# A change to a kernel

A Trainium2 kernel in raw Bass. Each change is traced through the code before it is run; then its result is given, and at the end why.

## The inputs

From the reference program:

~~~python
kernel_name = 'mk_decoder_preln_d1_seqx_r2_4a93a6'
~~~

The reference program's inputs, by name, type and shape:

~~~text
x: float32 [2, 1024, 512]
ctx_1024: float32 [2, 2048, 512]
mask_BxSxS2_if1: int32 [2, 1024, 2048]
L0_attn_Wq: float32 [1024, 512]
L0_attn_Wk: float32 [1024, 512]
L0_attn_Wv: float32 [1024, 512]
L0_attn_Wo: float32 [512, 1024]
L0_attn_bo: float32 [512]
L0_attn_q_scale: float32 [16, 1, 64]
L0_attn_k_scale: float32 [16, 1, 64]
L0_xattn_w_q: float32 [512, 512]
L0_xattn_w_k: float32 [512, 512]
L0_xattn_w_v: float32 [512, 512]
L0_xattn_w_o: float32 [512, 512]
L0_ffn_Win: float32 [512, 64]
L0_ffn_bin_: float32 [64]
L0_ffn_W1: float32 [64, 16]
L0_ffn_b1: float32 [64, 16]
L0_ffn_W2: float32 [64, 16]
L0_ffn_b2: float32 [64]
L0_ffn_Wout: float32 [64, 512]
L0_ffn_bout: float32 [512]
~~~

## The kernel

This version passes the check below. Parts that the changes do not touch are left out, as marked.

~~~python
from contextlib import ExitStack
import concourse.bass as bass
from concourse import mybir
P = 128
B, N, D = 2, 1024, 512
L = 2048
H, DH = 16, 64
DK = 32
INNER = H * DH
T = B * N
M, HID = 64, 16
LN_EPS = 1e-5
# ... lines 13 to 48 left out
def decoder_layer(nc, x, ctxT, mask, wqkv, wo_xwqT, bo, qk_scale, xwkvT, xwoT,
                  win, bin_, w1, b1, w2, b2, wout, bout, out):
    top = ExitStack()
    with top:
# ... lines 53 to 66 left out
        ident = top.enter_context(nc.sbuf_tensor("ident", [P, P], F32))
# ... lines 68 to 83 left out
        def parts(stack, name, chunks):
            return [stack.enter_context(nc.sbuf_tensor(f"{name}_{k}", [P, chunks, D], F32R)) for k in ("hi", "lo")]
# ... lines 86 to 92 left out
        ffn_tiles = [top.enter_context(nc.sbuf_tensor(name, shape, F32)) for name, shape in (
# ... lines 94 to 110 left out
        output_projection(nc, sem, "e", attn2T_dram, sum2_dram, rsum2_dram, xwo, None,
                          x1_dram, None, ident, ffn=(ffn_tiles, s_ffn, out))
def self_attention(nc, sem, x, wqkv, qk_scale, attnT_dram, sum1_dram, ident, ones, ones_block, s_const,
                   scratch, flags, flag):
    with ExitStack() as outer:
# ... lines 116 to 138 left out
        with ExitStack() as ctx:
# ... lines 140 to 157 left out
            s_xn, s_tr, s_hi, s_lo = sem("ln_xn"), sem("ln_tr"), sem("ln_hi"), sem("ln_lo")
# ... lines 159 to 187 left out
            def _(dve):
                def low(n):
                    dve.wait_ge(s_hi, n + 1)
                    dve.tensor_tensor(xnT_lo[:, :, n * P:(n + 1) * P],
                                      tp[:, n % NB, :].rearrange("p (c t) -> p c t", c=DC),
                                      xnT_hi[:, :, n * P:(n + 1) * P].bitcast(F32), ALU.subtract).then_inc(s_lo, 1)
# ... lines 194 to 204 left out
                for i in range(4):
# ... lines 206 to 208 left out
                    for n in range(4 * i, 4 * i + 4):
                        if n >= NB:
                            dve.wait_ge(s_tr, n - NB + 1)
                        dve.tensor_scalar(xn[:, n % NB, :], xt[:, n, :], mv[:, n, 0:1], rstd[:, n:n + 1],
                                          ALU.subtract, ALU.mult).then_inc(s_xn, 1)
# ... lines 214 to 217 left out
                dve.tensor_tensor(prod[:], both_scales[:, :, 0], both_scales[:, :, 1], ALU.mult).then_inc(s_prod, 1)
                dve.wait_ge(s_prod, 1)
                dve.tensor_tensor(prod2[:], prod[:], prod[:], ALU.mult).then_inc(s_prod, 1)
# ... lines 221 to 228 left out
            def _(pe):
                pe.wait_ge(s_const, CONSTS)
                for n in range(tiles):
                    pe.wait_ge(s_xn, n + 1)
                    if n >= NB:
                        pe.wait_ge(s_lo, n - NB + 1)
# ... lines 235 to 238 left out
            def _(act):
                act.wait_ge(s_const, CONSTS)
                act.activation(ones_block[:], blocks[:], ACT.Copy)
                for n in range(tiles):
# ... lines 243 to 245 left out
                    act.activation(xnT_hi[:, :, n * P:(n + 1) * P],
                                   tp[:, n % NB, :].rearrange("p (c t) -> p c t", c=DC), ACT.Copy).then_inc(s_hi, 1)
        with ExitStack() as inner:
# ... lines 249 to 275 left out
            s_hi = sem("a_hi")
            s_lo = sem("a_lo")
# ... lines 278 to 289 left out
            def _(sp):
                def duplicate(v, par, k):
                    cols = slice(k * HALF, (k + 1) * HALF)
                    sp.wait_ge(s_hi, 8 * v + 4 * k + 4)
                    sp.wait_ge(s_lo, 8 * v + 4 * k + 4)
# ... lines 295 to 345 left out
            def _(pe):
                def project(v, par, p, b, t, first=False):
                    m = m_ps[t % 2]
                    if t in (0, 1):
# ... lines 350 to 352 left out
                        if not first:
                            pe.wait_ge(s_lo, 8 * v)
# ... lines 355 to 360 left out
                    else:
                        pe.wait_ge(s_lo, 8 * v + 4)
# ... lines 363 to 376 left out
                def scores(u, par, j, first=False):
                    if j == 0:
                        pe.wait_ge(s_hi, 8 * u + 8)
                        pe.wait_ge(s_lo, 8 * u + 8)
# ... lines 381 to 402 left out
                def sums(u, par):
                    pe.wait_ge(s_acc, 14 * (u + 1))
                    if isinstance(u, int) and u >= 2 * PAIRS - 2:
                        pe.wait_ge(s_lo, 8 * 2 * PAIRS)
# ... lines 407 to 455 left out
            def _(act):
# ... lines 457 to 463 left out
                def high(v, par, p, k):
                    cols = slice(k * HALF, (k + 1) * HALF)
                    for i, st in enumerate((q_st, kh_st)):
                        act.wait_ge(s_tr, 4 * v + 2 * k + i + 1)
                        for h in range(2):
                            rows = slice(64 * h, 64 * h + 64)
                            act.activation(st[par][h][rows, cols], m_ps[i][rows, :], ACT.Copy,
                                           scale=scales[rows, i:i + 1]).then_inc(s_hi, 1)
# ... lines 472 to 488 left out
                def body(p, first, last):
                    for b in range(2):
# ... lines 491 to 494 left out
                        for j in range(1, TT):
                            exps(u, b, j, f0)
                            if nxt:
# ... lines 498 to 507 left out
                                if j == 6 and b == 0 and not last:
                                    act.wait_ge(s_proj, 8 * (u + 2))
                                    act.wait_ge(s_lo, 8 * (u + 2))
# ... lines 511 to 532 left out
            def _(dve):
# ... lines 534 to 539 left out
                def normalise(v, par, k):
# ... lines 541 to 545 left out
                    for t in range(2):
                        qk = qkv[par][:, 2 * k + t, 0:2 * P].rearrange("p (h d) -> p h d", d=DH)
                        last = dve.tensor_tensor(qk, qk,
                                                 rn[:, k % 2, 4 * t:4 * t + 4].unsqueeze(2).to_broadcast([P, 4, DH]),
                                                 ALU.mult)
                    last.then_inc(s_unit, 1)
                def low(v, par, p, k):
                    cols = slice(k * HALF, (k + 1) * HALF)
                    for i, (st, dst) in enumerate(((q_st, q_st), (kh_st, kl_st))):
                        for h in range(2):
                            rows = slice(64 * h, 64 * h + 64)
                            to = slice(64 - 64 * h, 128 - 64 * h) if i == 0 else rows
                            dve.wait_ge(s_hi, 8 * v + 4 * k + 2 * i + h + 1)
                            dve.scalar_tensor_tensor(out=dst[par][h][to, cols], in0=m_ps[i][rows, :],
                                                     scalar=scales[rows, i:i + 1],
                                                     in1=st[par][h][rows, cols].bitcast(F32),
                                                     op0=ALU.mult, op1=ALU.subtract).then_inc(s_lo, 1)
# ... lines 563 to 627 left out
def exact_inputs(nc, sem, xnT_hi, xnT_lo, wqkv, qk_scale, gq_dram, gk_dram, gv_dram, ident, flag):
    with ExitStack() as ctx:
# ... lines 630 to 695 left out
        def _(dve):
            taken = dve.value_load(flag, min_val=0, max_val=1)
            with dve.If(taken > 0):
                with dve.Fori(0, PAIRS) as p:
                    dve.wait_ge(s_whi, p + 1)
                    dve.tensor_tensor(w_lo[:], w_raw[:], w_hi[:].bitcast(F32), ALU.subtract).then_inc(s_wlo, 1)
                    with dve.Fori(0, B * TT) as t:
# ... lines 703 to 712 left out
                        dve.tensor_tensor(qk, qk, rn[:].unsqueeze(2).to_broadcast([P, 4, DH]), ALU.mult)\
# ... lines 714 to 732 left out
def exact_attention(nc, sem, tag, flag, G, HG, K, W, KT, scale, load_q, load_k, load_v, mask, store_o, store_sums, ones):
    with ExitStack() as ctx:
# ... lines 735 to 755 left out
        def s(name):
            return sem(tag + name)
# ... lines 758 to 768 left out
        def over_units(eng, work):
            for b in range(B):
                with eng.Fori(0, G) as g:
# ... lines 772 to 826 left out
        def _(dve):
            taken = dve.value_load(flag, min_val=0, max_val=1)
            with dve.If(taken > 0):
                def masked(step):
                    dve.wait_ge(s_sc, step + 1)
                    dve.tensor_scalar(logits[:], sc_ps[:], scale, None, ALU.mult).then_inc(s_v, 1)
# ... lines 833 to 837 left out
                    dve.tensor_scalar(penalty[:], keep[:], 1.0, 1e9, ALU.subtract, ALU.mult).then_inc(s_v, 1)
                    dve.tensor_tensor(kept[:], logits[:], keep[:], ALU.mult).then_inc(s_v, 1)
# ... lines 840 to 880 left out
def cross_flag(nc, ctx, sem, flag_data):
# ... lines 882 to 890 left out
    def vector(dve):
# ... lines 892 to 895 left out
        dve.tensor_tensor(prod[:], top_q[:], top_k[:], ALU.mult).then_inc(s_red, 1)
# ... lines 897 to 909 left out
def context_projections(nc, sem, ctxT, mask, xwkvT, k2_dram, v2_dram, ones_block, norm2_k, mask_min,
                        sum_dram, rsum_dram, ahead_dram, ahead):
    CH = L // HALF
    with ExitStack() as ctx:
# ... lines 914 to 925 left out
        CHUNKS = B * CH
        MP = mask_min.shape[1]
        mask_rows = mask.rearrange("b l t -> (b l t)").rearrange("(n i p v) -> i n p v", n=CHUNKS, i=MP, p=P)
        mask_sb = [sb(f"c_mask{i}", [P, B * L * N // (MP * CHUNKS * P)], mybir.dt.int32) for i in range(2)]
# ... lines 930 to 938 left out
        s_hi, s_lo = sem("c_hi"), sem("c_lo")
# ... lines 940 to 950 left out
        def _(sp):
# ... lines 952 to 965 left out
            with sp.Fori(0, CH) as jc:
                for b in range(B):
                    n = B * jc + b
                    sp.wait_ge(s_hi, n + 1)
                    sp.wait_ge(s_lo, n + 1)
# ... lines 971 to 978 left out
                    for g in range(GROUPS):
                        for i, part in enumerate((k_hi, k_lo)):
                            sp.dma_start(k2_dram[GROUPS * b + g, :, i, :, bass.ds(jc * HALF, HALF)],
                                         words(part[:, g, :])).then_inc(s_kst, 16)
# ... lines 983 to 992 left out
            for i in range(2):
                sp.wait_ge(s_mask[i], 16 * (MP // 2 * CHUNKS + 1))
            sp.wait_ge(s_rst, 16)
        @block.scalar
        def _(act):
# ... lines 998 to 1000 left out
            for i in range(2):
                act.wait_ge(s_w[i], 16)
                act.activation(w_hi[:, i], w_raw[:, i], ACT.Copy).then_inc(s_whi, 1)
                if i == 0:
                    act.wait_ge(s_raw[0], 16)
                    act.activation(c_hi[0][:], c_raw[0][:], ACT.Copy).then_inc(s_hi, 1)
            with act.Fori(0, CH) as jc:
                for b in range(B):
# ... lines 1009 to 1011 left out
                    act.activation(c_hi[1 - b][:], c_raw[1 - b][:], ACT.Copy).then_inc(s_hi, 1)
# ... lines 1013 to 1028 left out
        def _(dve):
# ... lines 1030 to 1034 left out
            for i in range(2):
                dve.wait_ge(s_whi, i + 1)
                dve.tensor_tensor(w_lo[:, i], w_raw[:, i], w_hi[:, i].bitcast(F32), ALU.subtract).then_inc(s_wlo, 1)
                if i == 0:
                    dve.wait_ge(s_hi, 1)
                    dve.tensor_tensor(c_lo[0][:], c_raw[0][:], c_hi[0][:].bitcast(F32), ALU.subtract).then_inc(s_lo, 1)
            dve.wait_ge(s_den, 16)
            dve.reciprocal(rden[:], den[:]).then_inc(s_rden, 1)
            with dve.Fori(0, CH) as jc:
                for b in range(B):
                    n = B * jc + b
                    dve.wait_ge(s_hi, n + 2)
                    dve.tensor_tensor(c_lo[1 - b][:], c_raw[1 - b][:], c_hi[1 - b][:].bitcast(F32),
                                      ALU.subtract).then_inc(s_lo, 1)
# ... lines 1049 to 1065 left out
        def _(pe):
# ... lines 1067 to 1069 left out
            with pe.Fori(0, CH) as jc:
                for b in range(B):
                    n = B * jc + b
                    pe.wait_ge(s_hi, n + 1)
                    pe.wait_ge(s_lo, n + 1)
# ... lines 1075 to 1267 left out
                                          ALU.add).then_inc(s_acc, 1)
                    else:
                        dve.wait_ge(s_acc, added(it, f, on_dve[on_dve.index(j) - 1], pair))
                        dve.tensor_tensor(acc[f][:, cols], acc[f][:, cols], probs[s % NP][:, cols],
                                          ALU.add).then_inc(s_acc, 1)
            def collect(it, f):
                dve.wait_ge(s_pv, STEPS * it + JT * (f + 1) + NP)
                dve.wait_ge(s_ost[f], 16 * (it + 1))
                dve.tensor_copy(o_sb[f][:], o_ps[:]).then_inc(s_osb, 1)
            def collect_sums(it, f):
                dve.wait_ge(s_den, NH * it + f + 1)
                dve.wait_ge(s_dst[f], 16 * (it + 1))
                dve.tensor_copy(den_sb[f][:], den_ps[:]).then_inc(s_dsb, 1)
            with dve.Fori(0, ITS) as it:
                for j in on_dve:
                    add(it, 0, j)
                collect(it, 0)
                add(it, 1, on_dve[0])
                collect_sums(it, 0)
                for j in on_dve[1:]:
                    add(it, 1, j)
                collect(it, 1)
                collect_sums(it, 1)
            dve.wait_ge(s_flag, 1)
def output_projection(nc, sem, tag, attn_dram, sum_dram, rsum_dram, w, bias, res_dram, keep_dram, ident, query=None, ffn=None):
    C, HP = rsum_dram.shape[1], rsum_dram.shape[2]
    W = P // HP
    CH = N // HALF
    CHUNKS = B * CH
    TC = HALF // P
    NY = 1 if ffn is None else 3
    with ExitStack() as ctx:
        def sb(name, shape, dt=F32):
            return ctx.enter_context(nc.sbuf_tensor(tag + name, shape, dt))
        w_hi, w_lo = w
        o_raw = sb("oraw", [P, C, HALF])
        r_bc = sb("rbc", [P, C, HALF])
        NO = 1 if ffn is None else 2
        o_hi = [sb(f"ohi{i}", [P, C, HALF], F32R) for i in range(NO)]
        o_lo = [sb(f"olo{i}", [P, C, HALF], F32R) for i in range(NO)]
        res = sb("res", [P, TC, D])
        y = sb("y", [P, NY, TC, D])
        xn = sb("xn", [P, TC, D])
        stats = sb("stats", [P, TC, 6])
        mv = sb("mv", [P, TC, 2])
        var = sb("var", [P, TC])
        rstd = sb("rstd", [P, TC])
        mhalf = sb("mhalf", [P, TC])
        xT_hi = sb("xThi", [P, DC, HALF], F32R)
        xT_lo = sb("xTlo", [P, DC, HALF], F32R)
        o_ps = [ctx.enter_context(nc.psum_tensor(f"{tag}o_ps{i}", [P, HALF], F32)) for i in range(TC)]
        t_ps = [ctx.enter_context(nc.psum_tensor(f"{tag}t_ps{i}", [P, HALF], F32)) for i in range(2)]
        z_ps = [ctx.enter_context(nc.psum_tensor(f"{tag}z_ps{i}", [P, HALF], F32)) for i in range(2)]
        if sum_dram is not None:
            den = sb("den", [P, SUMS])
            rden = sb("rden", [P, SUMS])
        if bias is not None:
            bias_bc = sb("bias", [P, D])
        if query is not None:
            (wq_hi, wq_lo), q2_dram, ones_block, norm2_q, ahead_dram, ahead = query
            ahead_raw = sb("ahead", [P, DC, D])
            q_hi = sb("qhi", [P, GROUPS, HALF], F32R)
            q_lo = sb("qlo", [P, GROUPS, HALF], F32R)
            q_sq = sb("qsq", [P, 2, HALF], F32R)
        else:
            (wi_raw, small, bin_sb, b2_sb, wo2, bout_bc), s_small, out = ffn
            HH = HID // 2
            NR = 4
            wi_hi = sb("wihi", [P, DC, P], F32R)
            wi_lo = sb("wilo", [P, DC, P], F32R)
            s_sb = sb("ssb", [P, HALF])
            relu = sb("relu", [P, NR, HALF])
            g_sb = sb("gsb", [P, 2, HALF])
            fin = sb("fin", [P, 2, D])
        turned = t_ps + z_ps
        def s(name):
            return sem(tag + "_" + name)
        s_den, s_rden, s_rst = s("den"), s("rden"), s("rst")
        s_bias, s_mhalf = s("bias"), s("mhalf")
        s_o = [s(f"o{i}") for i in range(2)]
# ... lines 1348 to 1354 stand in the diff
        s_xn, s_tr, s_thi, s_tlo = s("xn"), s("tr"), s("thi"), s("tlo")
        s_z = s("z")
        if query is not None:
            s_qhi, s_qlo, s_qst = s("qhi"), s("qlo"), s("qst")
            s_ahead, s_ahi = s("ahead"), s("ahi")
            s_qsq, s_norm, s_top = s("qsq"), s("norm"), s("top")
        else:
            s_wi = s("wi")
            s_s, s_relu, s_g = s("s"), s("relu"), s("g")
            s_f, s_yb, s_fin, s_fst = s("f"), s("yb"), s("fin"), [s("fst0"), s("fst1")]
# ... lines 1365 to 1370 stand in the diff
        def _(sp):
            def load_sums(n, k):
                for h in range(HP):
                    sp.dma_start(r_bc[h * W:(h + 1) * W, :, part(k)],
                                 rsum_dram[n // CH].rearrange("c h t -> h c t")[h]
                                 .rearrange("c (n t) -> c n t", n=2 * CH)[:, n % CH * 2 + k, :]
                                 .unsqueeze(0).to_broadcast([W, C, HALF // 2])).then_inc(s_rb[k], 16)
            def load_outputs(n, k):
                sp.dma_start(o_raw[:, :, part(k)], attn_dram[n // CH].rearrange("c q t -> q c t")
                             .rearrange("q c (n t) -> q c n t", n=2 * CH)[:, :, n % CH * 2 + k, :]).then_inc(s_o[k], 16)
            def store_queries(n):
                for g in range(GROUPS):
                    sp.wait_ge(s_qlo, GROUPS * n + g + 1)
                    for i, part in enumerate((q_hi, q_lo)):
                        sp.dma_start(q2_dram.rearrange("(b g) h s q t -> b g h s q t", g=GROUPS)
                                     [n // CH, g, :, i, :, n % CH * HALF:(n % CH + 1) * HALF],
                                     words(part[:, g, :])).then_inc(s_qst, 16)
            def store_result(n):
                for t in range(TC):
                    sp.wait_ge(s_fin, TC * n + t + 1)
                    sp.dma_start(tokens(out, n)[:, t, :], fin[:, t % 2, :]).then_inc(s_fst[t % 2], 16)
            if sum_dram is not None:
                sp.dma_start(den[:], by_partition(sum_dram)).then_inc(s_den, 16)
            load_outputs(0, 0)
            if sum_dram is not None:
                sp.wait_ge(s_rden, 1)
                sp.dma_start(by_partition(rsum_dram), rden[:]).then_inc(s_rst, 16)
                load_outputs(0, 1)
                sp.wait_ge(s_rst, 16)
                load_sums(0, 0)
                load_sums(0, 1)
                sp.dma_start(res[:], tokens(res_dram, 0)).then_inc(s_res, 16)
            else:
                load_sums(0, 0)
                load_outputs(0, 1)
                load_sums(0, 1)
                sp.dma_start(res[:], tokens(res_dram, 0)).then_inc(s_res, 16)
            if bias is not None:
                sp.dma_start(bias_bc[:], bias.partition_broadcast(P)).then_inc(s_bias, 16)
            if query is not None:
                sp.dma_start(ahead_raw[:], ahead_dram.rearrange("(c q) e -> q c e", q=P)).then_inc(s_ahead, 16)
# ... lines 1412 to 1418 stand in the diff
                if ffn is not None and n >= 2:
                    store_result(n - 2)
                if n < CHUNKS:
                    sp.wait_ge(s_y, TC * (n + 1))
                    if n + 1 < CHUNKS:
                        sp.dma_start(res[:], tokens(res_dram, n + 1)).then_inc(s_res, 16)
                    if keep_dram is not None:
                        sp.dma_start(tokens(keep_dram, n), y[:, 0]).then_inc(s_yst, 16)
                if query is not None and 1 <= n <= CHUNKS:
                    store_queries(n - 1)
            if keep_dram is not None:
                sp.wait_ge(s_yst, 16 * CHUNKS)
            if query is not None:
                sp.wait_ge(s_qst, 16 * 2 * GROUPS * CHUNKS)
            else:
                for i in range(2):
                    sp.wait_ge(s_fst[i], 8 * TC * CHUNKS)
        @block.gpsimd
        def _(pool):
            pool.memset(mhalf[:], -0.5).then_inc(s_mhalf, 1)
            pool.wait_ge(s_mhalf, 1)
            for n in range(CHUNKS):
                if bias is not None:
                    pool.wait_ge(s_bias, 16)
                    pool.wait_ge(s_res, 16 * (n + 1))
# ... lines 1444 to 1449 stand in the diff
                    pool.wait_ge(s_small, FFN_LOADS)
                    pool.wait_ge(s_rstd, n + 1)
                    pool.wait_ge(s_xn, TC * (n + 1))
                    pool.tensor_tensor(y[:, n % NY], y[:, n % NY], bout_bc[:].unsqueeze(1).to_broadcast([P, TC, D]),
                                       ALU.add).then_inc(s_yb, 1)
# ... lines 1455 to 1465 stand in the diff
                                  ALU.subtract)\
                    .then_inc(s_lo, 1)
            def residual(n, t):
                if t == 0:
                    if bias is not None:
                        dve.wait_ge(s_resb, n + 1)
                    else:
                        dve.wait_ge(s_res, 16 * (n + 1))
                    if keep_dram is not None and n >= 1:
                        dve.wait_ge(s_yst, 16 * n)
                    if n >= 1:
                        dve.wait_ge(s_xn, TC * n)
                    if ffn is not None and n >= NY:
                        dve.wait_ge(s_fin, TC * (n - NY + 1))
                dve.wait_ge(s_mm, TC * n + t + 1)
                dve.tensor_tensor(y[:, n % NY, t, :], o_ps[t][:], res[:, t, :], ALU.add).then_inc(s_y, 1)
                dve.wait_ge(s_y, TC * n + t + 1)
                dve.bn_stats(stats[:, t, :], y[:, n % NY, t, :]).then_inc(s_st, 1)
                dve.wait_ge(s_st, TC * n + t + 1)
                dve.bn_aggr(mv[:, t, :], stats[:, t, :]).then_inc(s_ag, 1)
            def variance(n):
                dve.wait_ge(s_ag, TC * (n + 1))
                dve.tensor_scalar(var[:], mv[:, :, 1], LN_EPS, None, ALU.add).then_inc(s_var, 1)
            def normalise(n):
                dve.wait_ge(s_rstd, n + 1)
                if n >= 1:
                    dve.wait_ge(s_tr, TC * n)
                for t in range(TC):
                    dve.tensor_scalar(xn[:, t, :], y[:, n % NY, t, :], mv[:, t, 0:1], rstd[:, t:t + 1],
                                      ALU.subtract, ALU.mult).then_inc(s_xn, 1)
            def low_transposed(n):
                for t in range(TC):
                    dve.wait_ge(s_thi, TC * n + t + 1)
                    cols = slice(t * P, (t + 1) * P)
                    dve.tensor_tensor(xT_lo[:, :, cols], turned[t][:].rearrange("p (c t) -> p c t", c=DC),
                                      xT_hi[:, :, cols].bitcast(F32), ALU.subtract).then_inc(s_tlo, 1)
            def low_queries(n, g):
                if g == 0 and n >= 1:
                    dve.wait_ge(s_qst, 16 * 2 * GROUPS * n)
                dve.wait_ge(s_qhi, GROUPS * n + g + 1)
                dve.tensor_tensor(q_lo[:, g, :], z_ps[g % 2][:], q_hi[:, g, :].bitcast(F32),
                                  ALU.subtract).then_inc(s_qlo, 1)
            def top_norm(n, g):
                dve.wait_ge(s_norm, GROUPS * n + g + 1)
                dve.tensor_reduce(norm2_q[:, n // CH, n % CH, g:g + 1], t_ps[g % 2][:], AX_X, ALU.max).then_inc(s_top, 1)
            def units_in(n):
                dve.wait_ge(s_small, FFN_LOADS)
                dve.wait_ge(s_z, n + 1)
                if n >= 1:
                    dve.wait_ge(s_relu, HH * n)
                dve.tensor_scalar(s_sb[:], z_ps[0][:], bin_sb[:, 0:1], None, ALU.add).then_inc(s_s, 1)
            def units_out(n):
                if n >= 2:
                    dve.wait_ge(s_f, TC * (n - 1))
                g = g_sb[:, n % 2, :]
                for j in range(HH):
                    dve.wait_ge(s_relu, HH * n + j + 1)
                    if j == 0:
                        dve.tensor_scalar(g, relu[:, 0, :], small[:, 2 * HH:2 * HH + 1], b2_sb[:, 0:1],
                                          ALU.mult, ALU.add).then_inc(s_g, 1)
                    else:
                        dve.wait_ge(s_g, HH * n + j)
                        dve.scalar_tensor_tensor(out=g, in0=relu[:, j % NR, :],
                                                 scalar=small[:, 2 * HH + j:2 * HH + j + 1], in1=g,
                                                 op0=ALU.mult, op1=ALU.add).then_inc(s_g, 1)
            def result(n, t):
                dve.wait_ge(s_yb, n + 1)
                dve.wait_ge(s_f, TC * n + t + 1)
                stores = n * TC // 2 + t // 2
                if stores:
                    dve.wait_ge(s_fst[t % 2], 16 * stores)
                dve.tensor_tensor(fin[:, t % 2, :], z_ps[(t + 1) % 2][:], y[:, n % NY, t, :], ALU.add)\
                    .then_inc(s_fin, 1)
            if sum_dram is not None:
# ... lines 1540 to 1546 stand in the diff
                dve.tensor_tensor(ahead[1][:], ahead_raw[:], words(ahead[0][:]), ALU.subtract)
            if ffn is not None:
                dve.wait_ge(s_wi, 1)
                dve.tensor_tensor(wi_lo[:], wi_raw[:], wi_hi[:].bitcast(F32), ALU.subtract).then_inc(s_wi, 1)
# ... lines 1551 to 1558 stand in the diff
                        if ffn is not None and t == 2 and n + 1 < CHUNKS:
                            low(n + 1, 0)
                            low(n + 1, 1)
                        if ffn is not None and n >= 2 and t >= 2:
                            result(n - 2, 2 * t - 4)
                            result(n - 2, 2 * t - 3)
                        if t == 0 and ffn is None and n >= 2:
                            top_norm(n - 2, 2)
                            top_norm(n - 2, 3)
                    variance(n)
                elif ffn is None:
                    for g in range(2, GROUPS):
                        top_norm(n - 2, g)
                elif n > CHUNKS:
                    for t in range(TC):
                        result(n - 2, t)
                if n == CHUNKS:
                    low_transposed(n - 1)
                if 1 <= n <= CHUNKS:
                    if ffn is None:
                        low_queries(n - 1, 0)
                    else:
                        units_in(n - 1)
                        if n == CHUNKS:
                            for t in range(TC):
                                result(n - 2, t)
                if ffn is None and n + 1 < CHUNKS:
                    low(n + 1, 0)
                    low(n + 1, 1)
                if 1 <= n <= CHUNKS:
                    if ffn is None:
                        for g in range(1, GROUPS):
                            low_queries(n - 1, g)
                    else:
                        if n < CHUNKS:
                            normalise(n)
                        units_out(n - 1)
                if n < CHUNKS and (ffn is None or n == 0):
                    normalise(n)
                if ffn is None and 1 <= n <= CHUNKS:
                    for g in range(2):
                        top_norm(n - 1, g)
        @block.scalar
# ... lines 1602 to 1608 stand in the diff
            def high_transposed(n):
                for t in range(TC):
                    act.wait_ge(s_tr, TC * n + t + 1)
                    act.activation(xT_hi[:, :, t * P:(t + 1) * P],
                                   turned[t][:].rearrange("p (c t) -> p c t", c=DC), ACT.Copy).then_inc(s_thi, 1)
            def high_queries(n):
                if n >= 1:
                    act.wait_ge(s_qst, 16 * 2 * GROUPS * n)
                for g in range(GROUPS):
                    act.wait_ge(s_z, GROUPS * n + g + 1)
                    act.activation(q_hi[:, g, :], z_ps[g % 2][:], ACT.Copy).then_inc(s_qhi, 1)
                    act.wait_ge(s_qhi, GROUPS * n + g + 1)
                    if GROUPS * n + g >= 2:
                        act.wait_ge(s_norm, GROUPS * n + g - 1)
                    act.activation(q_sq[:, g % 2, :], words(q_hi[:, g, :]), ACT.Square).then_inc(s_qsq, 1)
            def relus(n):
                act.wait_ge(s_s, n + 1)
                for j in range(HH):
                    if HH * n + j >= NR:
                        act.wait_ge(s_g, HH * n + j - NR + 1)
                    act.activation(relu[:, j % NR, :], s_sb[:], ACT.Relu, bias=small[:, HH + j:HH + j + 1],
                                   scale=small[:, j:j + 1]).then_inc(s_relu, 1)
            high(0)
            if query is not None:
                act.wait_ge(s_ahead, 16)
                act.activation(ahead[0][:], ahead_raw[:], ACT.Copy).then_inc(s_ahi, 1)
            if ffn is not None:
                act.wait_ge(s_small, FFN_LOADS)
                act.activation(wi_hi[:], wi_raw[:], ACT.Copy).then_inc(s_wi, 1)
            for n in range(CHUNKS + 1):
                if ffn is not None and n + 1 < CHUNKS:
                    high(n + 1)
                if n >= 1:
                    high_transposed(n - 1)
                if ffn is None and n + 1 < CHUNKS:
                    high(n + 1)
                if n >= 1:
                    if ffn is None:
                        high_queries(n - 1)
                    else:
                        relus(n - 1)
        @block.tensor
        def _(pe):
            def project(n, then):
                for t in range(TC):
                    if t % 2 == 0:
                        pe.wait_ge(s_hi, 2 * n + t // 2 + 1)
                        pe.wait_ge(s_lo, 2 * n + t // 2 + 1)
                    if n >= 1:
                        pe.wait_ge(s_y, TC * (n - 1) + t + 1)
                    tok = slice(t * P, (t + 1) * P)
                    for c in range(C):
                        pe.matmul(o_ps[t][:], o_hi[n % NO][:, c, tok], w_hi[:, c, :], start=(c == 0), stop=False)
                        pe.matmul(o_ps[t][:], o_hi[n % NO][:, c, tok], w_lo[:, c, :], start=False, stop=False)
                        last = pe.matmul(o_ps[t][:], o_lo[n % NO][:, c, tok], w_hi[:, c, :], start=False, stop=(c == C - 1))
                    last.then_inc(s_mm, 1)
                    if t == 0 and query is not None and n >= 2:
                        norm(n - 2, 2)
                        norm(n - 2, 3)
                    then(t)
            def transpose(n):
                if query is not None and n >= 1:
                    pe.wait_ge(s_top, GROUPS * n)
                for t in range(TC):
                    pe.wait_ge(s_xn, TC * n + t + 1)
                    if t < 2 and n >= 1:
                        pe.wait_ge(s_tlo, TC * n)
                    if t == 2 and n >= 1:
                        if query is not None:
                            pe.wait_ge(s_qlo, GROUPS * n)
                        else:
                            pe.wait_ge(s_s, n)
                            if n >= 2:
                                pe.wait_ge(s_fin, TC * (n - 1))
                    for c in range(DC):
                        last = pe.transpose(turned[t][:, c * P:(c + 1) * P], xn[:, t, c * P:(c + 1) * P], ident[:])
                    last.then_inc(s_tr, 1)
            def three(ps, a_hi, a_lo):
                for c in range(DC):
                    pe.matmul(ps, a_hi(c), xT_hi[:, c, :], start=(c == 0), stop=False)
# ... lines 1689 to 1705 left out
            def units(n):
# ... lines 1707 to 1709 left out
                done = n if n < CHUNKS - 1 else n - 1
# ... lines 1711 to 1713 left out
            def last_product(n, t):
                if t == 0:
                    pe.wait_ge(s_g, HH * (n + 1))
                    pe.wait_ge(s_tlo, TC * min(n + 2, CHUNKS))
                    pe.wait_ge(s_s, n + 1 if n + 2 < CHUNKS else CHUNKS)
# ... lines 1719 to 1722 left out
            for n in range(CHUNKS + 2):
                def then(t):
                    if t == 1 and 1 <= n <= CHUNKS:
                        transpose(n - 1)
                        if ffn is not None and n == CHUNKS:
                            units(n - 1)
                    if ffn is not None and n >= 2 and t >= 2:
                        last_product(n - 2, 2 * t - 4)
                        last_product(n - 2, 2 * t - 3)
                if n < CHUNKS:
# ... lines 1733 to 1739 left out
                if 1 <= n <= CHUNKS:
                    if ffn is None:
                        queries(n - 1)
                    elif n < CHUNKS:
# ... lines 1744 to 1774 left out
~~~

## The check

Each version is built for the chip and then run in the instruction-level simulator with its race detector on. The run must end, and the outputs must be finite and agree with the reference within bounds. A version can fail by a data race, a semaphore race, a deadlock, NaN or inf, wrong values, a read of memory that it has not written, or a refusal by the build. The simulator fills memory that was never written with NaN and refuses most reads of bytes that still belong to an earlier tile.

## Change 1, to the kernel above

~~~diff
--- before.py
+++ after.py
@@ -1348,7 +1348,8 @@
         s_rb = [s(f"rb{i}") for i in range(2)]
         s_res = s("res")
         s_resb = s("resb")
-        s_div, s_hi, s_lo = s("div"), s("hi"), s("lo")
+        s_div, s_divp = s("div"), s("divp")
+        s_hi, s_lo = s("hi"), s("lo")
         s_mm = s("mm")
         s_y, s_yst = s("y"), s("yst")
         s_st, s_ag, s_var, s_rstd = s("st"), s("ag"), s("var"), s("rstd")
@@ -1365,6 +1366,16 @@
         block = ctx.enter_context(nc.Block())
         def part(k):
             return slice(k * HALF // 2, (k + 1) * HALF // 2)
+        def divide(eng, n, k):
+            eng.wait_ge(s_o[k], 16 * (n + 1))
+            eng.wait_ge(s_rb[k], 16 * HP * (n + 1))
+            eng.tensor_tensor(o_raw[:, :, part(k)], o_raw[:, :, part(k)], r_bc[:, :, part(k)], ALU.mult)\
+                .then_inc(s_div if n == 0 else s_divp, 1)
+        def wait_divided(eng, n, k):
+            if n == 0:
+                eng.wait_ge(s_div, k + 1)
+            else:
+                eng.wait_ge(s_divp, 2 * (n - 1) + k + 1)
         def tokens(dram, n):
             return dram[n // CH].rearrange("(c t q) d -> c q t d", q=P, t=TC)[n % CH]
         @block.sync
@@ -1412,7 +1423,7 @@
             for n in range(CHUNKS + 2):
                 if n + 1 < CHUNKS:
                     for k in range(2):
-                        sp.wait_ge(s_div, 2 * n + k + 1)
+                        wait_divided(sp, n, k)
                         load_sums(n + 1, k)
                         sp.wait_ge(s_lo, 2 * n + k + 1)
                         load_outputs(n + 1, k)
@@ -1444,6 +1455,10 @@
                     pool.tensor_tensor(res[:], res[:], bias_bc[:].unsqueeze(1).to_broadcast([P, TC, D]), ALU.add)\
                         .then_inc(s_resb, 1)
                     pool.wait_ge(s_resb, n + 1)
+                if n + 1 < CHUNKS:
+                    for k in range(2):
+                        divide(pool, n + 1, k)
+                        wait_divided(pool, n + 1, k)
                 pool.wait_ge(s_var, n + 1)
                 pool.tensor_tensor(rstd[:], var[:], mhalf[:], ALU.pow).then_inc(s_rstd, 1)
                 if ffn is not None:
@@ -1455,11 +1470,6 @@
                     pool.wait_ge(s_yb, n + 1)
         @block.vector
         def _(dve):
-            def divide(n, k):
-                dve.wait_ge(s_o[k], 16 * (n + 1))
-                dve.wait_ge(s_rb[k], 16 * HP * (n + 1))
-                dve.tensor_tensor(o_raw[:, :, part(k)], o_raw[:, :, part(k)], r_bc[:, :, part(k)], ALU.mult)\
-                    .then_inc(s_div, 1)
             def low(n, k):
                 dve.wait_ge(s_hi, 2 * n + k + 1)
                 dve.tensor_tensor(o_lo[n % NO][:, :, part(k)], o_raw[:, :, part(k)], words(o_hi[n % NO][:, :, part(k)]),
@@ -1540,7 +1550,7 @@
                 dve.wait_ge(s_den, 16)
                 dve.reciprocal(rden[:], den[:]).then_inc(s_rden, 1)
             for k in range(2):
-                divide(0, k)
+                divide(dve, 0, k)
                 low(0, k)
             if query is not None:
                 dve.wait_ge(s_ahi, 1)
@@ -1551,8 +1561,6 @@
             for n in range(CHUNKS + 2):
                 if n < CHUNKS:
                     for t in range(TC):
-                        if n + 1 < CHUNKS and t - (2 if ffn is None else 0) in (0, 1):
-                            divide(n + 1, t % 2)
                         residual(n, t)
                         if t == 1 and n >= 1:
                             low_transposed(n - 1)
@@ -1602,7 +1610,7 @@
         def _(act):
             def high(n):
                 for k in range(2):
-                    act.wait_ge(s_div, 2 * n + k + 1)
+                    wait_divided(act, n, k)
                     if n >= NO:
                         act.wait_ge(s_mm, TC * (n - NO + 1))
                     act.activation(o_hi[n % NO][:, :, part(k)], o_raw[:, :, part(k)], ACT.Copy).then_inc(s_hi, 1)
~~~

### Trace

**Step 1. The hunks.**
- Semaphore list: `s_divp` is added and `s_hi, s_lo` move to their own line.
- Helpers: `divide(eng, n, k)` touches `s_o[k]`, `s_rb[k]`, `o_raw`, `r_bc`, then `s_div` for n == 0 or `s_divp` otherwise. `wait_divided` picks the matching semaphore.
- Sync: the wait before `load_sums(n + 1, k)` becomes `wait_divided(sp, n, k)`.
- Gpsimd: for n + 1 < CHUNKS, two divides of chunk n+1, each followed by a self-wait, before `s_var`.
- Vector: the local `divide` goes, chunk 0 uses `divide(dve, 0, k)`, and the divide calls inside the t loop go.
- Scalar: `high` uses `wait_divided(act, n, k)`.

**Step 2. Thresholds.** N = 1024. The projections use PSUM tiles `[P, HALF]` with TC = HALF // P tiles. `turned = t_ps + z_ps` has four entries indexed by t, so TC = 4, HALF = 512, CH = 2, CHUNKS = 4. Vector divides chunk 0, taking `s_div` to 1 and 2. Pool divides chunks 1, 2, 3, taking `s_divp` to 1..6. The wait is `2 * (n - 1) + k + 1`: chunk 1 gives 1, 2; chunk 2 gives 3, 4; chunk 3 gives 5, 6. `high(3)` waits for 5 and 6, both reached. Sync waits for chunks 0..2 only, at most 4. The pool self-wait after `divide(pool, n + 1, k)` uses n + 1, so at n = 0 it waits for 1, then 2. Each wait names the increment just issued.

**Step 3. Is either semaphore incremented by two engines?** `s_div if n == 0 else s_divp` leaves `s_div` to Vector and `s_divp` to Pool. Pool waits for each increment before the next, so value v means exactly the first v divides. On Vector, `low(0, 0)` stands between the two divides and waits `s_hi` 1, which follows `s_div` 1. Neither count is ambiguous.

**Step 4. Is the Pool instruction legal?** `o_raw` and `r_bc` come from `sb(...)`, F32 in SBUF, and no PSUM is named. The shapes are `[P, C, 256]` on all three operands. The output equals the first input element by element, and each core works on its own 16 partitions, so the warning about Q7 cores reading each other's partitions does not arise. Pool already runs `tensor_tensor` with add and pow here. The Trainium skill describes elementwise multiplication on GpSimd as slower, not forbidden. Integer dtypes are not involved.

**Step 5. What orders `o_raw` and `r_bc`?** Take k = 0, chunk 1. Sync waits `s_div >= 1`, then loads `r_bc` part 0. The old reader is finished. It then waits `s_lo >= 1`. `low(0, 0)` waited on `s_hi` 1, so both the Scalar read and the Vector read of the old bytes are finished before `load_outputs(1, 0)`. Pool waits `s_o[0] >= 32` and `s_rb[0] >= 32 * HP`, the full totals of two chunks, and no third chunk's DMA can be in flight because those loads wait for `s_divp >= 1` and `s_lo >= 3`. That matches the rule in the Trainium skill's DMA page that only the full count means landed data. Scalar waits `s_divp >= 1` and reads; Vector reads in `low(1, 0)` after `s_hi >= 3`, which follows the Scalar read and so the Pool write. A middle trip, chunk 2: loads after `s_divp` 1 and `s_lo` 3; the divide waits 48. Last, chunk 3: it waits 64, and no load follows.

**Step 6. Did the removed Vector divides order anything else?** Their waits were `s_o` and `s_rb`. `residual` reads `o_ps` after `s_mm` and `res` after `s_resb` or `s_res`. `y` reuse is held by `s_xn`, `s_yst`, `s_fin`. `mv` is rewritten after `s_xn >= TC * n`. `var` is rewritten after the earlier `normalise` waited `s_rstd`. `o_lo` is held by `s_hi`, behind Scalar's `s_mm` wait in `high`. None leans on the removed waits.

**Step 7. Deadlock, query form (NO = 1).** Pool trip n first raises `s_resb`, so `residual(n, 0)` is not held by the divide. It then needs the chunk n+1 loads. Sync trip n issues them after chunk n is divided (Pool trip n-1) and after `low(n, ...)` (Vector trip n-1). The end of Sync trip n-1 needs `s_y` and `store_queries(n - 2)`, whose `low_queries` also belongs to Vector trip n-1. At n = 0 the loads need only the chunk 0 preamble. `rstd` of chunk n now comes behind the divide of n+1: does anything in that divide need `rstd` n? The loads depend on trip n-1 work only, so no. Vector then passes `low(n + 1, ...)` before `normalise(n)`. Scalar reaches `high(n + 1)` after `high_transposed(n - 1)`, which PE feeds in `project(n)` at t == 1. `s_mm >= TC * (n + 1)` needs only `project(n)`. The chain ends. At n = 3 the divide is skipped.

**Step 8. Deadlock, ffn form.** This is tighter, since `low(n + 1, ...)` stands inside the Vector t loop at t == 2, and `high(n + 1)` precedes `high_transposed(n - 1)` on Scalar. `low_transposed(n - 1)` at t == 1 thus needs the divide of n+1. Pool gets there after finishing trip n-1, which waits `s_xn >= TC * n` and its own `s_yb`. Chunk n-1's `normalise` ran in Vector trip n-1, so that is met before trip n.
Trip 0: Pool waits for chunk 1 loads, which need `s_div` and `s_lo` from the preamble. Trip 1: chunk 2 loads need `s_divp` 1, 2 and `s_lo` 3, 4; the latter are raised at t == 2 of Vector trip 0. Sync's trip 0 end needs `s_y >= 4`, also trip 0.
Trip 2: Sync issues chunk 3 loads before `store_result(0)`. The results of chunk 0 come after `low(3, ...)`, so Sync does not wait for them first. Scalar's `s_mm >= 8` for `high(3)` needs `project(1)` only. `relus(n - 2)` ahead of it needs `units_in(n - 2)` from Vector trip n-1, and its `s_g` waits are met by `units_out(n - 2)`, also trip n-1. That function follows `normalise(n - 1)`, which needs Pool trip n-1's `rstd`, itself behind the divide of n; that is available by the same induction. Trip 3 has no divide. No cycle appears.

**Step 9. Remaining places.** `divide` is defined before any engine body, after `o_raw`, `r_bc`, `s_o`, `s_rb`. The loop variable `part` in `store_queries` is local there. The change adds one semaphore per call of `output_projection`, two in all. The limit is the 256 on the core, of which some are reserved; `sem` and part of the lists are left out, so the total cannot be formed. Some PE lines are left out too; printed `project` waits on `s_hi` and `s_lo`, and nothing printed still waits on `s_div` beyond 2. The arithmetic is the same fp32 product, so values hold.

**Step 10. Weighing.** No fault was found. The riskiest new access is Pool's in-place write of `o_raw` for chunk n+1. It is closed before by `eng.wait_ge(s_o[k], 16 * (n + 1))` behind Sync's `sp.wait_ge(s_lo, 2 * n + k + 1)`, and after by `wait_divided(act, n, k)`. What remains is the unseen semaphore total. The forecast is that the version passes.

Verdict before the run: it passes the check (chance of passing: 90 in 100).

### Result

The version passed the check.

## Why change 1 passed

A near version failed with a semaphore race:

~~~text
SemaphoreRace: Pool (I-7476) increments semaphore 138:b_div from 2 to 3 and is not ordered after SP (I-7381)'s wait for it >= 2, which can be met by DVE (I-7527) (incremented it to 2) and also by this update: on hardware the wait may pass after either.
~~~

From that version to this one:

~~~diff
--- before.py
+++ after.py
@@ -1349,5 +1349,6 @@
         s_res = s("res")
         s_resb = s("resb")
-        s_div, s_hi, s_lo = s("div"), s("hi"), s("lo")
+        s_div, s_divp = s("div"), s("divp")
+        s_hi, s_lo = s("hi"), s("lo")
         s_mm = s("mm")
         s_y, s_yst = s("y"), s("yst")
@@ -1366,4 +1367,14 @@
         def part(k):
             return slice(k * HALF // 2, (k + 1) * HALF // 2)
+        def divide(eng, n, k):
+            eng.wait_ge(s_o[k], 16 * (n + 1))
+            eng.wait_ge(s_rb[k], 16 * HP * (n + 1))
+            eng.tensor_tensor(o_raw[:, :, part(k)], o_raw[:, :, part(k)], r_bc[:, :, part(k)], ALU.mult)\
+                .then_inc(s_div if n == 0 else s_divp, 1)
+        def wait_divided(eng, n, k):
+            if n == 0:
+                eng.wait_ge(s_div, k + 1)
+            else:
+                eng.wait_ge(s_divp, 2 * (n - 1) + k + 1)
         def tokens(dram, n):
             return dram[n // CH].rearrange("(c t q) d -> c q t d", q=P, t=TC)[n % CH]
@@ -1413,5 +1424,5 @@
                 if n + 1 < CHUNKS:
                     for k in range(2):
-                        sp.wait_ge(s_div, 2 * n + k + 1)
+                        wait_divided(sp, n, k)
                         load_sums(n + 1, k)
                         sp.wait_ge(s_lo, 2 * n + k + 1)
@@ -1434,9 +1445,4 @@
                 for i in range(2):
                     sp.wait_ge(s_fst[i], 8 * TC * CHUNKS)
-        def divide(eng, n, k):
-            eng.wait_ge(s_o[k], 16 * (n + 1))
-            eng.wait_ge(s_rb[k], 16 * HP * (n + 1))
-            eng.tensor_tensor(o_raw[:, :, part(k)], o_raw[:, :, part(k)], r_bc[:, :, part(k)], ALU.mult)\
-                .then_inc(s_div, 1)
         @block.gpsimd
         def _(pool):
@@ -1453,5 +1459,5 @@
                     for k in range(2):
                         divide(pool, n + 1, k)
-                        pool.wait_ge(s_div, 2 * (n + 1) + k + 1)
+                        wait_divided(pool, n + 1, k)
                 pool.wait_ge(s_var, n + 1)
                 pool.tensor_tensor(rstd[:], var[:], mhalf[:], ALU.pow).then_inc(s_rstd, 1)
@@ -1605,5 +1611,5 @@
             def high(n):
                 for k in range(2):
-                    act.wait_ge(s_div, 2 * n + k + 1)
+                    wait_divided(act, n, k)
                     if n >= NO:
                         act.wait_ge(s_mm, TC * (n - NO + 1))
~~~

The easiest place to break was the handover of the divide from Vector (chunk 0) to Pool (chunks 1 to 3). `.then_inc(s_div if n == 0 else s_divp, 1)` keeps each count with one engine, and `wait_divided` reads the matching one. Pool also waits on its own count after each divide, so a value names exactly the divides that are finished.

The near version ended `divide` with `.then_inc(s_div, 1)` for both engines. Its message names Pool's increment of `b_div` from 2 to 3 and SP's wait for 2, which by the code is `sp.wait_ge(s_div, 2 * n + k + 1)` at n = 0, k = 1.

Before that wait, SP has already issued both loads of chunk 1, half 0. They need only `s_div` 1 and `s_lo` 1, and both precede Vector's `divide(0, 1)`. Pool's `divide(1, 0)` therefore needs nothing from Vector's second divide or from SP's wait. Pool could supply the second count, and SP could then load `r_bc` half 1 while Vector still needs it (not run).

The deciding rule is in the message: an increment that a wait does not count but that can also meet it must be ordered after that wait or after the increments that the wait counts. In the new version `s_div` stops at 2, with Vector alone incrementing it.

On a chip. No chip run of this version is shown, and a pass in the simulator leaves that open.

The trace in hindsight. The forecast was right. Step 3 decided it: `s_div` belongs to Vector, `s_divp` to Pool, each in order. Step 5 adds the reuse order of `o_raw` and `r_bc`, and steps 7 and 8 the absence of a cycle.

Recounted: `s_divp` runs to 6, SP waits for at most 4 of it, Pool's `s_o[k]` waits are 32, 48 and 64, and `high(3)` waits `s_mm` 8 in the ffn form (NO = 2) and 12 in the query form (NO = 1).

Step 9's "two in all" rests on left-out call lines; the tag `b_div` in the message fits a second call. The result settles the open doubt over the semaphore total and the unseen PE lines, for the build and the simulator only.

To carry over. When some iterations of a counted step move to another engine, check whether the new engine's first increment can arrive before the old engine's last one, with waiters on the shared count; a semaphore per incrementing engine, with every waiter remapped, closes this.
